# A change to a kernel

A Trainium2 kernel in Tile. Each change is traced through the code before it is run; then its result is given, and at the end why.

## The inputs

The reference program's inputs, by name, type and shape:

~~~text
x: float32 [4, 256, 256]
itok_BxS_13_99985: int32 [4, 256]
ctx_2048: float32 [4, 256, 256]
itok_BxS_0_1023: int32 [4, 256]
mask_BxSx4224_bf0: bool [4, 256, 528]
L0_ffn_gate_w: float32 [256, 768]
L0_ffn_up_w: float32 [256, 768]
L0_ffn_down_w: float32 [768, 256]
L0_ffn_gate_scale: float32 [768]
L0_ffn_up_scale: float32 [768]
L0_ffn_down_scale: float32 [256]
L1_ffn_w1: float32 [704, 256]
L1_ffn_w2: float32 [256, 704]
L1_ffn_w3: float32 [704, 256]
L2_xattn_wq: float32 [256, 256]
L2_xattn_wk: float32 [256, 256]
L2_xattn_wv: float32 [256, 256]
L2_xattn_wo: float32 [256, 256]
L2_ffn_gate_w: float32 [1024, 256]
L2_ffn_gate_b: float32 [1024]
L2_ffn_val_w: float32 [1024, 256]
L2_ffn_val_b: float32 [1024]
L2_ffn_out_w: float32 [256, 1024]
L2_ffn_out_b: float32 [256]
L3_xattn_W_kvc: float32 [256, 64]
L3_xattn_W_dq: float32 [256, 96]
L3_xattn_W_uq: float32 [96, 2048]
L3_xattn_W_qr: float32 [96, 1024]
L3_xattn_W_uk: float32 [64, 2048]
L3_xattn_W_kr: float32 [64, 64]
L3_xattn_W_uv: float32 [64, 2048]
L3_xattn_W_o: float32 [2048, 256]
L3_ffn_gate_w: float32 [256, 64]
L3_ffn_gate_proj_w: float32 [64, 256, 96]
L3_ffn_up_proj_w: float32 [64, 256, 96]
L3_ffn_down_proj_w: float32 [64, 96, 256]
~~~

## The kernel

This version passes the check below. Parts that the changes do not touch are left out, as marked.

~~~python
from contextlib import ExitStack
import numpy as np
import concourse.bacc as bacc
import concourse.bass as bass
import concourse.tile as tile
from concourse import mybir
from concourse._compat import with_exitstack
from concourse.bass_utils import run_bass_kernel_spmd
from concourse.masks import make_identity
F32 = mybir.dt.float32
BF16 = mybir.dt.bfloat16
I32 = mybir.dt.int32
AF = mybir.ActivationFunctionType
ALU = mybir.AluOpType
AX = mybir.AxisListType
P = 128
B, S, D = 4, 256, 256
NTOK = B * S
NT = NTOK // P
CH = 512
NCH = NTOK // CH
TPC = CH // P
LN_EPS = 1e-5
QEPS = 1e-5
ROUND = 1.5 * 2.0**23
# ... lines 26 to 30 left out
H3, HD3, R3, QC3, KVC3, LOOKBACK = 16, 128, 64, 96, 64, 8
NEG = 1e30
E3, I3, K3 = 64, 96, 8
GU_GROUP, DN_GROUP = 4, 8
CAP = 192
RPP = 2 * CAP // P
NROWS = E3 * CAP
NPAIR = NTOK * K3
HW = D + 2
def chunks_of(n):
    return [(i, min(P, n - i)) for i in range(0, n, P)]
@with_exitstack
def model(ctx: ExitStack, tc: tile.TileContext, a: dict, out: bass.AP):
    nc = tc.nc
    PSUM = bass.MemoryType.PSUM
    const = ctx.enter_context(tc.tile_pool(name="const", bufs=1))
    psum = ctx.enter_context(tc.tile_pool(name="psum", bufs=2, space=PSUM))
    small = ctx.enter_context(tc.tile_pool(name="small", bufs=6))
    before_experts = ExitStack()
    stage = before_experts.enter_context(tc.tile_pool(name="stage", bufs=8))
    acts = before_experts.enter_context(tc.tile_pool(name="acts", bufs=2))
    dram = ctx.enter_context(tc.tile_pool(name="dram", bufs=1, space=bass.MemoryType.DRAM))
    def ps_mm(shape, name):
        return psum.tile(shape, F32, tag="mm", name=name, bufs=4)
    def ps_tp(shape, name, dtype=F32):
        return psum.tile(shape, dtype, tag="tp", name=name, bufs=2)
    def ps_acc(shape, name):
        return psum.tile(shape, F32, tag="acc", name=name, bufs=2)
    def staged(parts, cols, name):
        t = stage.tile([P, K3 * HW], F32, tag="stg", name=name)
        return t[:parts, :cols]
    def act2(shape, name, dtype=F32):
        return acts.tile(shape, dtype, tag="act2", name=name, bufs=12)
    def act4(shape, name):
        return acts.tile(shape, F32, tag="act4", name=name, bufs=8)
    def scal(n, name):
        return small.tile([P, n], F32, tag=f"s{n}", name=name)
    xb = [const.tile([P, 2, D], F32, tag=f"x{b}", name=f"x{b}") for b in range(B)]
    def x_t(t):
        return xb[t // 2][:, t % 2, :]
    for b in range(B):
        nc.sync.dma_start(xb[b], a["x"][b].rearrange("(h p) d -> p h d", p=P))
    ctxT = const.tile([P, 2, NTOK], F32, tag="ctxT", name="ctxT")
    nc.scalar.dma_start(ctxT, a["ctxT"].rearrange("(c p) r -> p c r", p=P))
    ids = const.tile([P, 2 * NT], I32, tag="ids", name="ids")
    nc.sync.dma_start(ids, a["ids"])
    ident = const.tile([P, P], F32, tag="ident", name="ident")
    make_identity(nc, ident)
    identb = const.tile([P, P], BF16, tag="identb", name="identb")
    nc.vector.tensor_copy(identb, ident)
    ones = const.tile([P, P], F32, tag="ones", name="ones")
    nc.gpsimd.memset(ones, 1.0)
    mhalf = const.tile([P, 1], F32, tag="mhalf", name="mhalf")
# ... lines 84 to 96 left out
    sc0 = const.tile([P, 12], F32, tag="sc0", name="sc0")
    nc.sync.dma_start(sc0, a["w0_scales"])
    def row_bcast(name, n):
        t = const.tile([P, n], F32, tag=name, name=name)
        nc.sync.dma_start(t, a[name].partition_broadcast(P))
        return t
    dsc0 = row_bcast("w0_dscale", D)
    cx = const.tile([P, NT, D], F32, tag="cx", name="cx")
    nc.sync.dma_start(cx, a["ctx"].rearrange("b (h p) d -> p (b h) d", p=P))
    hs = dram.tile([NROWS, HW], F32, tag="hs", name="hs")
    yd = dram.tile([NPAIR, D], F32, tag="yd", name="yd")
    blank = const.tile([P, HW], F32, tag="blank", name="blank")
# ... lines 109 to 118 left out
    def layernorm(t, pool=None):
        st = small.tile([P, 6], F32, tag="bst", name="bst")
        nc.vector.bn_stats(st, x_t(t))
        mv = scal(2, "mv")
        nc.vector.bn_aggr(mv, st)
        rstd = scal(1, "rstd")
        nc.gpsimd.tensor_scalar(rstd, mv[:, 1:2], LN_EPS, None, ALU.add)
        nc.gpsimd.tensor_tensor(rstd, rstd, mhalf, ALU.pow)
        h = (pool or acts).tile([P, D], F32, tag="h", name="h", bufs=2 if pool else 4)
        nc.vector.tensor_scalar(h, x_t(t), mv[:, 0:1], rstd, ALU.subtract, ALU.mult)
        return h
    def ln_transposed(c):
        hT = act4([P, 2, CH], "hT")
        for k in range(TPC):
            h = layernorm(c * TPC + k)
            tp = ps_tp([P, 2, P], "tp_h")
            for dc in range(2):
                nc.tensor.transpose(tp[:, dc, :], h[:, dc * P : (dc + 1) * P], ident)
            nc.scalar.copy(hT[:, :, k * P : (k + 1) * P], tp)
        return hT
    def add_to_x(t, y):
        nc.vector.tensor_add(x_t(t), y, x_t(t))
    def softmax_rows(e, s, rows, scale):
        nb = scal(rows, "nb")
        nc.vector.tensor_reduce(nb, s, AX.X, ALU.max, negate=True)
        if scale != 1.0:
            nc.gpsimd.tensor_scalar(nb, nb, scale, None, ALU.mult)
        tot = scal(rows, "tot")
        for r in range(rows):
            nc.scalar.activation(
                e[:, r, :], s[:, r, :], AF.Exp, bias=nb[:, r : r + 1], scale=scale,
                accum_out=tot[:, r : r + 1],
            )
        inv = scal(rows, "inv")
        nc.vector.reciprocal(inv, tot)
        for r in range(rows):
            nc.vector.tensor_scalar_mul(e[:, r, :], e[:, r, :], inv[:, r : r + 1])
    def fp8_round(w):
        m = act4(w.shape, "q8")
        nc.vector.tensor_scalar(
            m.bitcast(I32), w.bitcast(I32), 0x7F800000, None, ALU.bitwise_and
        )
        nc.vector.tensor_scalar(m, m, 2.0**-6, 1.5 * 2.0**20, ALU.max, ALU.mult)
        nc.vector.tensor_add(w, w, m)
        nc.vector.tensor_sub(w, w, m)
        nc.vector.tensor_scalar(m, w, 1.1 * 2.0**119, 0.0, ALU.mult, ALU.mult)
        nc.gpsimd.tensor_add(w, w, m)
    def ternary(parts, n_weights, name):
        ab = scal(len(parts), name + "_ab")
        nc.gpsimd.memset(ab, 0.0)
        for k, (w, _) in enumerate(parts):
            nc.vector.tensor_reduce(
                ab[: w.shape[0], k : k + 1], w, AX.X, ALU.add, apply_absolute_value=True
            )
        ps = ps_acc([P, len(parts)], "ps_ab")
        nc.tensor.matmul(ps, ones, ab, start=True, stop=True)
        mean = const.tile([P, 1], F32, tag=name + "_m", name=name + "_m")
        nc.vector.tensor_reduce(mean, ps, AX.X, ALU.add)
        nc.vector.tensor_scalar(mean, mean, 1.0 / n_weights, QEPS, ALU.mult, ALU.max)
        inv = scal(1, name + "_i")
        nc.vector.reciprocal(inv, mean)
        for w, q in parts:
            r = inv[: w.shape[0]]
            nc.vector.tensor_scalar(w, w, r, 1.0, ALU.mult, ALU.min)
            nc.vector.tensor_scalar(w, w, -1.0, ROUND, ALU.max, ALU.add)
            nc.vector.tensor_scalar(q, w, ROUND, None, ALU.subtract)
        return mean
    def quantise(src, n, c_w):
        am = scal(1, "am")
        nc.vector.tensor_reduce(am, src, AX.X, ALU.max, apply_absolute_value=True)
# ... lines 189 to 202 left out
    def transposed_bf16(q, n):
        cs = chunks_of(n)
        tp = ps_tp([P, len(cs), P], "tp_q", BF16)
        qT = act2([P, len(cs), P], "qT", BF16)
        for k, (o, w) in enumerate(cs):
            nc.tensor.transpose(tp[:w, k, :], q[:, o : o + w], identb)
        full = n // P
        nc.scalar.copy(qT[:, :full, :], tp[:, :full, :])
        if n % P:
            nc.scalar.copy(qT[: n % P, full, :], tp[: n % P, full, :])
        return qT
    idf = const.tile([P, 2 * NT], F32, tag="idf", name="idf")
    nc.vector.tensor_copy(idf, ids)
    emask = const.tile([P, E0, NT], F32, tag="emask", name="emask")
# ... lines 217 to 227 left out
    def ctx_rows(dc, b, o, n):
        return ctxT[:, dc, b * S + o : b * S + o + n]
    for c in range(NCH):
        hT = ln_transposed(c)
# ... lines 232 to 275 left out
    for c in range(NCH):
        hT = ln_transposed(c)
# ... lines 278 to 291 left out
        for k in range(TPC):
# ... lines 293 to 298 left out
            ys = acts.tile([P, D], F32, tag="ys", name="ys", bufs=2)
            nc.vector.tensor_mul(ys, y, dsc0)
            nc.gpsimd.tensor_add(x_t(c * TPC + k), ys, x_t(c * TPC + k))
    q1 = [const.tile([P, 2 * I1], BF16, tag=f"q1{k}", name=f"q1{k}") for k in range(2)]
    q12 = const.tile([P, 6 * D], BF16, tag="q12", name="q12")
# ... lines 304 to 375 left out
        for k, (_, w) in enumerate(cs):
# ... lines 377 to 381 left out
    q2 = [const.tile([P, 2 * I2], BF16, tag=f"q2{k}", name=f"q2{k}") for k in range(3)]
    mean2 = [ternary([(st2[k], q2[k])], I2 * D, f"t2{k}") for k in range(3)]
    w3 = {}
    for name, cols in (("w3_kvc", KVC3), ("w3_dq", QC3)):
        w3[name] = const.tile([P, 2, cols], F32, tag=name, name=name)
        nc.sync.dma_start(w3[name], a[name].rearrange("(c p) e -> p c e", p=P))
    for name in ("w3_kr", "w3_krot"):
        w3[name] = const.tile([KVC3, R3], F32, tag=name, name=name)
        nc.sync.dma_start(w3[name], a[name])
    rope = const.tile([P, 2, S], F32, tag="rope", name="rope")
    nc.sync.dma_start(rope[KVC3:, :, :], a["rope"])
    wq3 = staged(QC3, H3 * P, "wq3").rearrange("c (h k) -> c h k", h=H3)
    nc.sync.dma_start(wq3[:, :, KVC3:], a["w3_qr"].rearrange("c (h r) -> c h r", h=H3))
    wrot3 = const.tile([QC3, H3, R3], F32, tag="wrot3", name="wrot3")
    nc.sync.dma_start(wrot3, a["w3_qrot"].rearrange("c (h r) -> c h r", h=H3))
# ... lines 397 to 410 left out
    gate3 = const.tile([P, 2, E3], F32, tag="gate3", name="gate3")
    nc.sync.dma_start(gate3, a["w3_gate"].rearrange("(c p) e -> p c e", p=P))
    for c in range(NCH):
        hT = ln_transposed(c)
# ... lines 415 to 436 left out
        for bb in range(CH // S):
# ... lines 438 to 473 left out
    for t in range(NT):
# ... lines 475 to 500 left out
        ys = acts.tile([P, D], F32, tag="ys", name="ys", bufs=2)
        nc.vector.scalar_tensor_tensor(ys, y, ko, b2o, ALU.mult, ALU.add)
        nc.gpsimd.tensor_add(x_t(t), ys, x_t(t))
    for g in range(2):
        ps = ps_mm([QC3, 8, KVC3], "ps_A")
# ... lines 506 to 509 left out
        nc.vector.tensor_copy(wq3[:, g * 8 : (g + 1) * 8, :KVC3], ps)
    bo3 = staged(P, H3 // 2 * D, "bo3").rearrange("p (h e) -> p h e", h=H3 // 2)
    for hp in range(H3 // 2):
        ps = ps_acc([P, D], "ps_B")
# ... lines 514 to 520 left out
    kcat = const.tile([P, NTOK], F32, tag="kcat", name="kcat")
    kvc = const.tile([P, NT, KVC3], F32, tag="kvc", name="kvc")
    lat, rot = slice(0, KVC3), slice(KVC3, P)
    def rotated(dst, raw, turned):
        parts = []
        for k, src in enumerate((raw, turned)):
            t = act2([P, CH // S, S], "rt")
            nc.vector.tensor_mul(
                t[rot],
                src[rot, :].rearrange("p (b s) -> p b s", s=S),
                rope[rot, k, :].unsqueeze(1).to_broadcast([R3, CH // S, S]),
            )
            parts.append(t)
        nc.gpsimd.tensor_add(dst.rearrange("p (b s) -> p b s", s=S), parts[0][rot], parts[1][rot])
    for c in range(NCH):
        cols = slice(c * CH, (c + 1) * CH)
        ps = ps_mm([P, CH], "ps_kv")
        for dc in range(2):
            nc.tensor.matmul(
                ps[lat, :], w3["w3_kvc"][:, dc, :], ctxT[:, dc, cols], start=dc == 0, stop=dc == 1
            )
        nc.scalar.copy(kcat[lat, cols], ps[lat, :])
        raw, turned = ps_mm([P, CH], "ps_kr"), ps_mm([P, CH], "ps_kt")
        nc.tensor.matmul(raw[rot, :], w3["w3_kr"], kcat[lat, cols], start=True, stop=True)
        nc.tensor.matmul(turned[rot, :], w3["w3_krot"], kcat[lat, cols], start=True, stop=True)
        rotated(kcat[rot, cols], raw, turned)
    for t in range(NT):
        ps = ps_acc([P, KVC3], "ps_kvc")
        for dc in range(2):
            nc.tensor.matmul(
                ps, ctxT[:, dc, t * P : (t + 1) * P], w3["w3_kvc"][:, dc, :],
                start=dc == 0, stop=dc == 1,
            )
        nc.vector.tensor_copy(kvc[:, t, :], ps)
    kpos_i = const.tile([P, S], I32, tag="kpos_i", name="kpos_i")
    nc.gpsimd.iota(kpos_i, pattern=[[1, S]], base=0, channel_multiplier=0)
    kpos = const.tile([P, S], F32, tag="kpos", name="kpos")
    nc.vector.tensor_copy(kpos, kpos_i)
    wmask = staged(P, NT * S, "wmask").rearrange("p (t k) -> p t k", t=NT)
    for t in range(NT):
        d = acts.tile([P, S], F32, tag="ys", name="d", bufs=2)
        nc.vector.tensor_scalar(d, kpos, idf[:, NT + t : NT + t + 1], None, ALU.subtract)
        m = wmask[:, t, :]
        nc.vector.tensor_scalar(m, d, 0.0, None, ALU.is_le)
        nc.vector.scalar_tensor_tensor(m, d, float(-LOOKBACK), m, ALU.is_ge, ALU.mult)
        nc.vector.tensor_scalar(m, m, 1.0, NEG, ALU.subtract, ALU.mult)
    for c in range(NCH):
        hT = ln_transposed(c)
        ps = ps_mm([QC3, CH], "ps_qc")
        for dc in range(2):
            nc.tensor.matmul(
                ps, w3["w3_dq"][:, dc, :], hT[:, dc, :], start=dc == 0, stop=dc == 1
            )
        qc = act2([QC3, CH], "qc")
        nc.scalar.copy(qc, ps)
        uT = [act4([P, 2, CH], "uT") for _ in range(H3 // 4)]
        for hd in range(H3):
            raw, turned = ps_mm([P, CH], "ps_q"), ps_mm([P, CH], "ps_qt")
            nc.tensor.matmul(raw, wq3[:, hd, :], qc, start=True, stop=True)
            nc.tensor.matmul(turned[rot, :], wrot3[:, hd, :], qc, start=True, stop=True)
            qcat = act2([P, CH], "qcat")
            nc.scalar.copy(qcat[lat, :], raw[lat, :])
            rotated(qcat[rot, :], raw, turned)
            ur = slice((hd % 2) * KVC3, (hd % 2 + 1) * KVC3)
            for bb in range(CH // S):
                b, o = c * (CH // S) + bb, bb * S
                s = ps_mm([P, 2, S], "ps_s3")
                for qt in range(2):
                    nc.tensor.matmul(
                        s[:, qt, :], qcat[:, o + qt * P : o + (qt + 1) * P],
                        kcat[:, b * S : (b + 1) * S], start=True, stop=True,
                    )
                e = act2([P, 2, S], "e3")
                nc.vector.scalar_tensor_tensor(
                    e, s, (HD3 + R3) ** -0.5, wmask[:, 2 * b : 2 * b + 2, :], ALU.mult, ALU.add
                )
                softmax_rows(e, e, 2, 1.0)
                tp = ps_tp([P, 2, S], "tp_e3")
                for kc in range(2):
                    for qt in range(2):
                        nc.tensor.transpose(
                            tp[:, kc, qt * P : (qt + 1) * P], e[:, qt, kc * P : (kc + 1) * P], ident
                        )
                eT = act2([P, 2, S], "eT3")
                nc.scalar.copy(eT, tp)
                pu = ps_acc([P, S], "ps_u3")
                for kc in range(2):
                    nc.tensor.matmul(
                        pu[ur, :], kvc[:, 2 * b + kc, :], eT[:, kc, :], start=kc == 0, stop=kc == 1
                    )
                nc.scalar.copy(uT[hd // 4][ur, hd // 2 % 2, o : o + S], pu[ur, :])
        for k in range(TPC):
            y = ps_acc([P, D], "ps_y")
            for hp in range(H3 // 2):
                nc.tensor.matmul(
                    y, uT[hp // 2][:, hp % 2, k * P : (k + 1) * P], bo3[:, hp, :],
                    start=hp == 0, stop=hp == H3 // 2 - 1,
                )
            add_to_x(c * TPC + k, y)
    tri = const.tile([P, P], BF16, tag="tri", name="tri")
# ... lines 621 to 623 left out
        channel_multiplier=-1,
    )
    onesb = const.tile([P, P], BF16, tag="onesb", name="onesb")
    nc.gpsimd.memset(onesb, 1.0)
    first_i = const.tile([P, E3], I32, tag="first_i", name="first_i")
    nc.gpsimd.iota(first_i, pattern=[[-CAP, E3]], base=NROWS, channel_multiplier=0)
    first = const.tile([P, E3], F32, tag="first", name="first")
    nc.vector.tensor_copy(first, first_i)
    sel = const.tile([P, NT, E3], BF16, tag="sel", name="sel")
    rwo = const.tile([P, NT, E3], F32, tag="rwo", name="rwo")
    slots = const.tile([P, NT, K3], I32, tag="slots", name="slots")
    over = const.tile([P, NT], F32, tag="over", name="over")
    puts = []
    for c in range(NCH):
        hT = act4([P, 2, CH], "hT")
        for k in range(TPC):
            t = c * TPC + k
            h = layernorm(t)
            tp = ps_tp([P, 2, P], "tp_h")
            for dc in range(2):
                nc.tensor.transpose(tp[:, dc, :], h[:, dc * P : (dc + 1) * P], ident)
            nc.scalar.copy(hT[:, :, k * P : (k + 1) * P], tp)
            ps = ps_acc([P, E3], "ps_l")
            for dc in range(2):
                nc.tensor.matmul(
                    ps, hT[:, dc, k * P : (k + 1) * P], gate3[:, dc, :],
                    start=dc == 0, stop=dc == 1,
                )
            lg = acts.tile([P, E3], F32, tag="lg", name="lg", bufs=2)
            nc.vector.tensor_copy(lg, ps)
            top = scal(K3, "top")
            nc.vector.max(top, lg)
            rest = acts.tile([P, E3], F32, tag="rest", name="rest", bufs=2)
            nc.vector.match_replace(rest, top, lg, -3.0e38)
            nc.vector.tensor_tensor(sel[:, t, :], rest, lg, ALU.not_equal)
            pos = ps_acc([P, E3], "ps_pos")
            for u in range(t + 1):
                nc.tensor.matmul(
                    pos, onesb if u < t else tri, sel[:, u, :], start=u == 0, stop=u == t
                )
            ok = acts.tile([P, E3], F32, tag="ok", name="ok", bufs=2)
            nc.vector.scalar_tensor_tensor(ok, pos, float(CAP), sel[:, t, :], ALU.is_lt, ALU.mult)
            v = acts.tile([P, E3], F32, tag="v", name="v", bufs=2)
# ... lines 667 to 673 left out
            nb = scal(1, "nb1")
            nc.vector.tensor_scalar(nb, top[:, 0:1], -1.0, None, ALU.mult)
            nc.scalar.activation(lg, lg, AF.Exp, bias=nb)
# ... lines 677 to 682 left out
            nc.vector.tensor_sub(rwo[:, t, :], lg, ok)
            nc.vector.tensor_reduce(over[:, t : t + 1], rwo[:, t, :], AX.X, ALU.max)
            eq = act2([P, K3, E3], "eq")
# ... lines 686 to 690 left out
            hx = staged(P, K3 * HW, "hx").rearrange("p (j d) -> p j d", j=K3)
            nc.gpsimd.iota(
                hx[:, :, D : D + 1].bitcast(I32), pattern=[[1, K3], [0, 1]], base=t * P * K3,
                channel_multiplier=K3,
            )
            nc.scalar.copy(hx[:, :, :D], h.unsqueeze(1).to_broadcast([P, K3, D]))
            nc.vector.tensor_reduce(hx[:, :, D + 1], eq, AX.X, ALU.add)
            for j in range(K3):
                put = nc.gpsimd.indirect_dma_start(
                    out=hs[:, :],
                    out_offset=bass.IndirectOffsetOnAxis(ap=slots[:, t, j : j + 1], axis=0),
                    in_=hx[:, j, :], in_offset=None, bounds_check=NROWS - 1, oob_is_err=False,
# ... lines 703 to 705 left out
                puts.append(put.ins)
    before_experts.close()
    moe = ctx.enter_context(tc.tile_pool(name="moe", bufs=2, reuse_waits="tile"))
    def moe_tile(shape, tag, bufs):
        return moe.tile(shape, F32, tag=tag, name=tag, bufs=bufs)
    backs = []
    for p in range(E3 // 2):
# ... lines 713 to 719 left out
        rows = slice(e * CAP, (e + 2) * CAP)
        hb = moe_tile([P, RPP, HW], "hb", 4)
        ld = nc.sync.dma_start(
            hb.rearrange("p j d -> p (j d)"), hs[rows, :].rearrange("(p j) d -> p (j d)", p=P)
        )
        for put in puts:
            tc.add_manual_dep(
                ld.ins, put.name,
                mybir.DependencyInfo(mybir.DependencyClass.Sync, mybir.DependencyReason.DATA),
                reason="the table is whole",
            )
        hbT = moe_tile([P, 2, RPP, P], "hbT", 2)
        for dc in range(2):
# ... lines 733 to 736 left out
        pg, pu = ps_mm([I3, 2, RPP, P // 2], "ps_g3"), ps_mm([I3, 2, RPP, P // 2], "ps_u3")
        for k, ps in enumerate((pg, pu)):
# ... lines 739 to 775 left out
    ps = ps_acc([P, NT], "ps_over")
    nc.tensor.matmul(ps, ones, over, start=True, stop=True)
    left = scal(1, "left")
    nc.vector.tensor_reduce(left, ps, AX.X, ALU.add)
    left_i = small.tile([P, 1], I32, tag="left_i", name="left_i", bufs=1)
    nc.vector.tensor_scalar(left_i, left, 0.0, None, ALU.is_gt)
    rv = nc.values_load(left_i[0:1, 0:1], min_val=0, max_val=1)
    with tc.If(rv > 0):
        hTs = [moe_tile([P, 2, CH], "hT_left", 2) for _ in range(NCH)]
        for t in range(NT):
            h = layernorm(t, moe)
# ... lines 787 to 813 left out
    for t in range(NT):
        gat = moe_tile([P, K3, D], "gat", 3)
        ld = nc.sync.dma_start(
            gat, yd[t * P * K3 : (t + 1) * P * K3, :].rearrange("(p j) d -> p j d", p=P)
        )
        for back in backs:
            tc.add_manual_dep(
# ... lines 821 to 833 left out
def finish(nc, xb, out):
    for b in range(B):
        nc.sync.dma_start(out[b].rearrange("(h p) d -> p h d", p=P), xb[b])
def rope_tables():
    half = R3 // 2
    inv = (1.0 / np.float32(10000.0) ** (np.arange(half, dtype=np.float32) / np.float32(half)))
    ang = np.arange(S, dtype=np.float32)[None, :] * inv.astype(np.float32)[:, None]
    cos, sin = np.cos(ang), np.sin(ang)
    return np.stack(
        [np.concatenate([cos, cos]), np.concatenate([-sin, sin])], axis=1
    ).astype(np.float32)
def halves_swapped(w, n):
    r, c = w.shape
    return w.reshape(r, c // n, 2, n // 2)[:, :, ::-1].reshape(r, c)
def by_head_transposed(w, n_heads):
    return w.reshape(w.shape[0], n_heads, -1).transpose(2, 1, 0)
def laid_out(i):
    by_tile = lambda v: v.reshape(NT, P).T
    cols = lambda v: v.reshape(-1, P).T
    gu = np.stack([i["L3_ffn_gate_proj_w"], i["L3_ffn_up_proj_w"]])
    arrays = {
# ... lines 855 to 880 left out
        "w3_qr": i["L3_xattn_W_qr"],
        "w3_qrot": halves_swapped(i["L3_xattn_W_qr"], R3),
# ... lines 883 to 892 left out
def kernel(**inputs):
# ... lines 894 to 896 left out
    for name, v in arrays.items():
        in_map[f"in_{name}"] = v
        aps[name] = nc.dram_tensor(
            f"in_{name}", v.shape, mybir.dt.from_np(v.dtype), kind="ExternalInput"
        ).ap()
    out = nc.dram_tensor("out", (B, S, D), F32, kind="ExternalOutput").ap()
# ... lines 903 to 907 left out
~~~

## The check

Each version is built for the chip and then run in the instruction-level simulator with its race detector on. The run must end, and the outputs must be finite and agree with the reference within bounds. A version can fail by a data race, a semaphore race, a deadlock, NaN or inf, wrong values, a read of memory that it has not written, or a refusal by the build. The simulator fills memory that was never written with NaN and refuses most reads of bytes that still belong to an earlier tile. Tile gives a tile its slot at its first write; tiles of one tag take their slots in the order in which the code first writes them, while other ready work may be reordered; a deadlock over slots is found when the kernel is built.

## Change 1, to the kernel above

~~~diff
--- before.py
+++ after.py
@@ -1,4 +1,5 @@
 from contextlib import ExitStack
+from functools import partial
 import numpy as np
 import concourse.bacc as bacc
 import concourse.bass as bass
@@ -31,6 +32,7 @@
 H3, HD3, R3, QC3, KVC3, LOOKBACK = 16, 128, 64, 96, 64, 8
 NEG = 1e30
 E3, I3, K3 = 64, 96, 8
+ORDERED = {mybir.EngineType.PE, mybir.EngineType.DVE, mybir.EngineType.Activation}
 GU_GROUP, DN_GROUP = 4, 8
 CAP = 192
 RPP = 2 * CAP // P
@@ -48,7 +50,8 @@
     small = ctx.enter_context(tc.tile_pool(name="small", bufs=6))
     before_experts = ExitStack()
     stage = before_experts.enter_context(tc.tile_pool(name="stage", bufs=8))
-    acts = before_experts.enter_context(tc.tile_pool(name="acts", bufs=2))
+    before_attention = before_experts.enter_context(ExitStack())
+    acts = before_attention.enter_context(tc.tile_pool(name="acts", bufs=2))
     dram = ctx.enter_context(tc.tile_pool(name="dram", bufs=1, space=bass.MemoryType.DRAM))
     def ps_mm(shape, name):
         return psum.tile(shape, F32, tag="mm", name=name, bufs=4)
@@ -116,7 +119,7 @@
         hs[:, :].rearrange("(p j) d -> p j d", p=P),
         blank.unsqueeze(1).to_broadcast([P, NROWS // P, HW]),
     )
-    def layernorm(t, pool=None):
+    def layernorm(t, pool=None, bufs=4):
         st = small.tile([P, 6], F32, tag="bst", name="bst")
         nc.vector.bn_stats(st, x_t(t))
         mv = scal(2, "mv")
@@ -124,7 +127,7 @@
         rstd = scal(1, "rstd")
         nc.gpsimd.tensor_scalar(rstd, mv[:, 1:2], LN_EPS, None, ALU.add)
         nc.gpsimd.tensor_tensor(rstd, rstd, mhalf, ALU.pow)
-        h = (pool or acts).tile([P, D], F32, tag="h", name="h", bufs=2 if pool else 4)
+        h = (pool or acts).tile([P, D], F32, tag="h", name="h", bufs=bufs)
         nc.vector.tensor_scalar(h, x_t(t), mv[:, 0:1], rstd, ALU.subtract, ALU.mult)
         return h
     def ln_transposed(c):
@@ -382,18 +385,24 @@
     q2 = [const.tile([P, 2 * I2], BF16, tag=f"q2{k}", name=f"q2{k}") for k in range(3)]
     mean2 = [ternary([(st2[k], q2[k])], I2 * D, f"t2{k}") for k in range(3)]
     w3 = {}
-    for name, cols in (("w3_kvc", KVC3), ("w3_dq", QC3)):
-        w3[name] = const.tile([P, 2, cols], F32, tag=name, name=name)
-        nc.sync.dma_start(w3[name], a[name].rearrange("(c p) e -> p c e", p=P))
+    w3["w3_dq"] = const.tile([P, 2, QC3], F32, tag="w3_dq", name="w3_dq")
+    nc.sync.dma_start(w3["w3_dq"], a["w3_dq"].rearrange("(c p) e -> p c e", p=P))
+    w3["w3_kvc"] = const.tile([P, 2, 2, KVC3], F32, tag="w3_kvc", name="w3_kvc")
+    for i in range(2):
+        nc.sync.dma_start(
+            w3["w3_kvc"][:, :, i, :], a["w3_kvc"].rearrange("(c p) e -> p c e", p=P)
+        )
     for name in ("w3_kr", "w3_krot"):
-        w3[name] = const.tile([KVC3, R3], F32, tag=name, name=name)
-        nc.sync.dma_start(w3[name], a[name])
+        w3[name] = const.tile([KVC3, 2, R3], F32, tag=name, name=name)
+        for i in range(2):
+            nc.sync.dma_start(w3[name][:, i, :], a[name])
     rope = const.tile([P, 2, S], F32, tag="rope", name="rope")
-    nc.sync.dma_start(rope[KVC3:, :, :], a["rope"])
-    wq3 = staged(QC3, H3 * P, "wq3").rearrange("c (h k) -> c h k", h=H3)
-    nc.sync.dma_start(wq3[:, :, KVC3:], a["w3_qr"].rearrange("c (h r) -> c h r", h=H3))
-    wrot3 = const.tile([QC3, H3, R3], F32, tag="wrot3", name="wrot3")
-    nc.sync.dma_start(wrot3, a["w3_qrot"].rearrange("c (h r) -> c h r", h=H3))
+    for i in range(2):
+        nc.sync.dma_start(rope[i * R3 : (i + 1) * R3, :, :], a["rope"])
+    wq3 = staged(QC3, 2 * H3 * R3, "wq3").rearrange("c (k h) -> c k h", k=2)
+    nc.sync.dma_start(wq3[:, 1, :], a["w3_qr"])
+    wrot3 = const.tile([QC3, H3 * R3], F32, tag="wrot3", name="wrot3")
+    nc.sync.dma_start(wrot3, a["w3_qrot"])
     uqT = staged(P, H3 * QC3, "w3_uqT").rearrange("p (h c) -> p h c", h=H3)
     nc.sync.dma_start(uqT, a["w3_uqT"])
     kv_st = staged(P, 2 * H3 * KVC3, "w3_ukvT")
@@ -507,7 +516,7 @@
             nc.tensor.matmul(
                 ps[:, k, :], uqT[:, g * 8 + k, :], ukT[:, g * 8 + k, :], start=True, stop=True
             )
-        nc.vector.tensor_copy(wq3[:, g * 8 : (g + 1) * 8, :KVC3], ps)
+        nc.vector.tensor_copy(wq3[:, 0, g * CH : (g + 1) * CH], ps)
     bo3 = staged(P, H3 // 2 * D, "bo3").rearrange("p (h e) -> p h e", h=H3 // 2)
     for hp in range(H3 // 2):
         ps = ps_acc([P, D], "ps_B")
@@ -518,105 +527,68 @@
                 start=True, stop=True,
             )
         nc.scalar.copy(bo3[:, hp, :], ps)
-    kcat = const.tile([P, NTOK], F32, tag="kcat", name="kcat")
-    kvc = const.tile([P, NT, KVC3], F32, tag="kvc", name="kvc")
-    lat, rot = slice(0, KVC3), slice(KVC3, P)
-    def rotated(dst, raw, turned):
-        parts = []
-        for k, src in enumerate((raw, turned)):
-            t = act2([P, CH // S, S], "rt")
-            nc.vector.tensor_mul(
-                t[rot],
-                src[rot, :].rearrange("p (b s) -> p b s", s=S),
-                rope[rot, k, :].unsqueeze(1).to_broadcast([R3, CH // S, S]),
-            )
-            parts.append(t)
-        nc.gpsimd.tensor_add(dst.rearrange("p (b s) -> p b s", s=S), parts[0][rot], parts[1][rot])
+    keys3 = staged(P, 2 * NTOK, "keys3").rearrange("p (i s) -> p i s", i=2)
+    kvc = const.tile([P, NT, KVC3 + 1], F32, tag="kvc", name="kvc")
+    lower, upper = slice(0, KVC3), slice(KVC3, P)
+    def latent(dst, ps):
+        nc.scalar.copy(dst[lower, 0], ps[lower])
+        nc.scalar.copy(dst[upper, 1], ps[upper])
+    def turn(ps, k, pool, tag, bufs):
+        t = pool.tile([P, 2, S], F32, tag=tag, name="rt", bufs=bufs)
+        nc.vector.tensor_mul(t, ps, rope[:, k, :].unsqueeze(1).to_broadcast([P, 2, S]))
+        return t
+    def rotated(dst, parts):
+        nc.gpsimd.tensor_add(dst[lower, 1], parts[0][lower], parts[1][lower])
+        nc.gpsimd.tensor_add(dst[upper, 0], parts[0][upper], parts[1][upper])
     for c in range(NCH):
         cols = slice(c * CH, (c + 1) * CH)
         ps = ps_mm([P, CH], "ps_kv")
         for dc in range(2):
             nc.tensor.matmul(
-                ps[lat, :], w3["w3_kvc"][:, dc, :], ctxT[:, dc, cols], start=dc == 0, stop=dc == 1
-            )
-        nc.scalar.copy(kcat[lat, cols], ps[lat, :])
-        raw, turned = ps_mm([P, CH], "ps_kr"), ps_mm([P, CH], "ps_kt")
-        nc.tensor.matmul(raw[rot, :], w3["w3_kr"], kcat[lat, cols], start=True, stop=True)
-        nc.tensor.matmul(turned[rot, :], w3["w3_krot"], kcat[lat, cols], start=True, stop=True)
-        rotated(kcat[rot, cols], raw, turned)
+                ps, w3["w3_kvc"][:, dc].rearrange("p i e -> p (i e)"), ctxT[:, dc, cols],
+                start=dc == 0, stop=dc == 1,
+            )
+        latent(keys3[:, :, cols], ps)
+        raw, turned = ps_mm([P, 2, S], "ps_kr"), ps_mm([P, 2, S], "ps_kt")
+        for ps, w in ((raw, w3["w3_kr"]), (turned, w3["w3_krot"])):
+            nc.tensor.matmul(
+                ps, w.rearrange("p i e -> p (i e)"), keys3[lower, 0, cols], start=True, stop=True
+            )
+        rotated(
+            keys3[:, :, cols].rearrange("p i (b s) -> p i b s", b=2),
+            [turn(ps, k, acts, "act2", 12) for k, ps in enumerate((raw, turned))],
+        )
     for t in range(NT):
         ps = ps_acc([P, KVC3], "ps_kvc")
         for dc in range(2):
             nc.tensor.matmul(
-                ps, ctxT[:, dc, t * P : (t + 1) * P], w3["w3_kvc"][:, dc, :],
+                ps, ctxT[:, dc, t * P : (t + 1) * P], w3["w3_kvc"][:, dc, 0, :],
                 start=dc == 0, stop=dc == 1,
             )
-        nc.vector.tensor_copy(kvc[:, t, :], ps)
+        nc.vector.tensor_copy(kvc[:, t, :KVC3], ps)
+    nc.gpsimd.memset(kvc[:, :, KVC3 :], 1.0)
     kpos_i = const.tile([P, S], I32, tag="kpos_i", name="kpos_i")
     nc.gpsimd.iota(kpos_i, pattern=[[1, S]], base=0, channel_multiplier=0)
     kpos = const.tile([P, S], F32, tag="kpos", name="kpos")
     nc.vector.tensor_copy(kpos, kpos_i)
-    wmask = staged(P, NT * S, "wmask").rearrange("p (t k) -> p t k", t=NT)
+    seg = idf[:, NT:]
+    wmask = const.tile([P, NT, S], BF16, tag="wmask", name="wmask")
     for t in range(NT):
         d = acts.tile([P, S], F32, tag="ys", name="d", bufs=2)
-        nc.vector.tensor_scalar(d, kpos, idf[:, NT + t : NT + t + 1], None, ALU.subtract)
-        m = wmask[:, t, :]
+        nc.vector.tensor_scalar(d, kpos, seg[:, t : t + 1], None, ALU.subtract)
+        m = act2([P, S], "m3")
         nc.vector.tensor_scalar(m, d, 0.0, None, ALU.is_le)
         nc.vector.scalar_tensor_tensor(m, d, float(-LOOKBACK), m, ALU.is_ge, ALU.mult)
-        nc.vector.tensor_scalar(m, m, 1.0, NEG, ALU.subtract, ALU.mult)
-    for c in range(NCH):
-        hT = ln_transposed(c)
-        ps = ps_mm([QC3, CH], "ps_qc")
-        for dc in range(2):
-            nc.tensor.matmul(
-                ps, w3["w3_dq"][:, dc, :], hT[:, dc, :], start=dc == 0, stop=dc == 1
-            )
-        qc = act2([QC3, CH], "qc")
-        nc.scalar.copy(qc, ps)
-        uT = [act4([P, 2, CH], "uT") for _ in range(H3 // 4)]
-        for hd in range(H3):
-            raw, turned = ps_mm([P, CH], "ps_q"), ps_mm([P, CH], "ps_qt")
-            nc.tensor.matmul(raw, wq3[:, hd, :], qc, start=True, stop=True)
-            nc.tensor.matmul(turned[rot, :], wrot3[:, hd, :], qc, start=True, stop=True)
-            qcat = act2([P, CH], "qcat")
-            nc.scalar.copy(qcat[lat, :], raw[lat, :])
-            rotated(qcat[rot, :], raw, turned)
-            ur = slice((hd % 2) * KVC3, (hd % 2 + 1) * KVC3)
-            for bb in range(CH // S):
-                b, o = c * (CH // S) + bb, bb * S
-                s = ps_mm([P, 2, S], "ps_s3")
-                for qt in range(2):
-                    nc.tensor.matmul(
-                        s[:, qt, :], qcat[:, o + qt * P : o + (qt + 1) * P],
-                        kcat[:, b * S : (b + 1) * S], start=True, stop=True,
-                    )
-                e = act2([P, 2, S], "e3")
-                nc.vector.scalar_tensor_tensor(
-                    e, s, (HD3 + R3) ** -0.5, wmask[:, 2 * b : 2 * b + 2, :], ALU.mult, ALU.add
-                )
-                softmax_rows(e, e, 2, 1.0)
-                tp = ps_tp([P, 2, S], "tp_e3")
-                for kc in range(2):
-                    for qt in range(2):
-                        nc.tensor.transpose(
-                            tp[:, kc, qt * P : (qt + 1) * P], e[:, qt, kc * P : (kc + 1) * P], ident
-                        )
-                eT = act2([P, 2, S], "eT3")
-                nc.scalar.copy(eT, tp)
-                pu = ps_acc([P, S], "ps_u3")
-                for kc in range(2):
-                    nc.tensor.matmul(
-                        pu[ur, :], kvc[:, 2 * b + kc, :], eT[:, kc, :], start=kc == 0, stop=kc == 1
-                    )
-                nc.scalar.copy(uT[hd // 4][ur, hd // 2 % 2, o : o + S], pu[ur, :])
-        for k in range(TPC):
-            y = ps_acc([P, D], "ps_y")
-            for hp in range(H3 // 2):
-                nc.tensor.matmul(
-                    y, uT[hp // 2][:, hp % 2, k * P : (k + 1) * P], bo3[:, hp, :],
-                    start=hp == 0, stop=hp == H3 // 2 - 1,
-                )
-            add_to_x(c * TPC + k, y)
+        nc.vector.tensor_scalar(wmask[:, t, :], m, 1.0, NEG, ALU.subtract, ALU.mult)
+    far, below = scal(NT, "far"), scal(NT, "below0")
+    nc.vector.tensor_scalar(below, seg, 0.0, None, ALU.is_lt)
+    nc.vector.scalar_tensor_tensor(far, seg, float(P - 1), below, ALU.is_gt, ALU.add)
+    ps = ps_acc([P, NT], "ps_far")
+    nc.tensor.matmul(ps, ones, far, start=True, stop=True)
+    n_far = scal(1, "n_far")
+    nc.vector.tensor_reduce(n_far, ps, AX.X, ALU.add)
+    far_i = small.tile([P, 1], I32, tag="far_i", name="far_i", bufs=1)
+    nc.vector.tensor_scalar(far_i, n_far, 0.0, None, ALU.is_gt)
     tri = const.tile([P, P], BF16, tag="tri", name="tri")
     nc.gpsimd.memset(tri, 1.0)
     nc.gpsimd.affine_select(
@@ -633,37 +605,177 @@
     rwo = const.tile([P, NT, E3], F32, tag="rwo", name="rwo")
     slots = const.tile([P, NT, K3], I32, tag="slots", name="slots")
     over = const.tile([P, NT], F32, tag="over", name="over")
-    puts = []
-    for c in range(NCH):
-        hT = act4([P, 2, CH], "hT")
-        for k in range(TPC):
-            t = c * TPC + k
-            h = layernorm(t)
-            tp = ps_tp([P, 2, P], "tp_h")
-            for dc in range(2):
-                nc.tensor.transpose(tp[:, dc, :], h[:, dc * P : (dc + 1) * P], ident)
-            nc.scalar.copy(hT[:, :, k * P : (k + 1) * P], tp)
-            ps = ps_acc([P, E3], "ps_l")
+    before_attention.close()
+    att = before_experts.enter_context(tc.tile_pool(name="att", bufs=2))
+    def att_tile(shape, tag, bufs=2):
+        return att.tile(shape, F32, tag=tag, name=tag, bufs=bufs)
+    class Queries:
+        def __init__(self, b):
+            self.b = b
+        def norm(self):
+            self.h = [layernorm(2 * self.b + k, att, 3) for k in range(2)]
+        def transpose(self):
+            self.hT = att_tile([P, 2, S], "hT")
+            for k, h in enumerate(self.h):
+                nc.scalar.copy(self.hT[:, :, k * P : (k + 1) * P], transposed(h))
+        def down(self):
+            ps = ps_mm([QC3, S], "ps_qc")
             for dc in range(2):
                 nc.tensor.matmul(
-                    ps, hT[:, dc, k * P : (k + 1) * P], gate3[:, dc, :],
-                    start=dc == 0, stop=dc == 1,
-                )
-            lg = acts.tile([P, E3], F32, tag="lg", name="lg", bufs=2)
-            nc.vector.tensor_copy(lg, ps)
+                    ps, w3["w3_dq"][:, dc, :], self.hT[:, dc, :], start=dc == 0, stop=dc == 1
+                )
+            self.qc = att_tile([QC3, S], "qc")
+            nc.scalar.copy(self.qc, ps)
+        def product(self, w, g, name):
+            ps = ps_mm([P, 2, S], name)
+            for k in range(2):
+                hp = 2 * g + k
+                nc.tensor.matmul(
+                    ps[:, k, :], w[:, hp * P : (hp + 1) * P], self.qc, start=True, stop=True
+                )
+            return ps
+        def first(self, g):
+            self.lat, self.raw = self.product(wq3[:, 0], g, "ps_ql"), self.product(wq3[:, 1], g, "ps_qr")
+        def first_out(self, g):
+            if g == 0:
+                self.q = [
+                    staged(P, H3 // 2 * S, f"q{i}").rearrange("p (h s) -> p h s", h=H3 // 2)
+                    for i in range(2)
+                ]
+            for i, r in enumerate((lower, upper)):
+                nc.scalar.copy(self.q[i][r, 2 * g : 2 * g + 2, :], self.lat[r])
+            self.parts = [turn(self.raw, 0, att, "rt", 4)]
+        def second(self, g):
+            self.turned = self.product(wrot3, g, "ps_qt")
+        def second_out(self, g):
+            self.parts.append(turn(self.turned, 1, att, "rt", 4))
+            for i, r in ((1, lower), (0, upper)):
+                nc.gpsimd.tensor_add(
+                    self.q[i][r, 2 * g : 2 * g + 2, :], self.parts[0][r], self.parts[1][r]
+                )
+    def transposed(h):
+        tp = ps_tp([P, 2, P], "tp_h")
+        for dc in range(2):
+            nc.tensor.transpose(tp[:, dc, :], h[:, dc * P : (dc + 1) * P], ident)
+        return tp
+    class Unit:
+        def __init__(self, nk, t, first, n, tail):
+            self.nk, self.t, self.first, self.n, self.tail = nk, t, first, n, tail
+        def scores(self, queries):
+            q = slice(self.t % 2 * P, (self.t % 2 + 1) * P)
+            b, n = self.t // 2, self.nk * P
+            self.s = ps_mm([P, self.n, n], "ps_s3")
+            nc.tensor.matmul(
+                self.s, identb, wmask[:, self.t, :n].unsqueeze(1).to_broadcast([P, self.n, n]),
+                start=True, stop=False,
+            )
+            for k in range(self.n):
+                hd = self.first + k
+                nc.tensor.matmul(
+                    self.s[:, k, :], queries.q[hd % 2][:, hd // 2, q],
+                    keys3[:, hd % 2, b * S : b * S + n], start=False, stop=k == self.n - 1,
+                )
+        def shift(self):
+            shape = [P, self.n, self.nk * P]
+            nm = scal(self.n, "nm")
+            nc.vector.tensor_reduce(nm, self.s, AX.X, ALU.max, negate=True)
+            self.e = att_tile(shape, "e3", 4)
+            nc.vector.tensor_tensor(self.e, self.s, nm.unsqueeze(2).to_broadcast(shape), ALU.add)
+        def exp(self):
+            nc.scalar.activation(self.e, self.e, AF.Exp, scale=(HD3 + R3) ** -0.5)
+        def transpose(self):
+            self.tp = ps_tp([P, self.n, self.nk, P], "tp_e3")
+            for k in range(self.n):
+                for kc in range(self.nk):
+                    nc.tensor.transpose(
+                        self.tp[:, k, kc, :], self.e[:, k, kc * P : (kc + 1) * P], ident
+                    )
+        def evict(self):
+            self.eT = att_tile([P, self.n, self.nk, P], "eT3", 3)
+            nc.scalar.copy(self.eT, self.tp)
+        def values(self):
+            self.u = ps_acc([P, self.n, KVC3 + 1], "ps_u3")
+            for k in range(self.n):
+                for kc in range(self.nk):
+                    nc.tensor.matmul(
+                        self.u[:, k, :], self.eT[:, k, kc, :], kvc[:, self.t // 2 * 2 + kc, :],
+                        start=kc == 0, stop=kc == self.nk - 1,
+                    )
+        def divide(self):
+            if self.first == 0:
+                self.tail.ut = att_tile([P, H3, KVC3], "ut")
+            inv = scal(self.n, "inv3")
+            nc.vector.reciprocal(inv, self.u[:, :, KVC3])
+            nc.vector.tensor_tensor(
+                self.tail.ut[:, self.first : self.first + self.n, :], self.u[:, :, :KVC3],
+                inv.unsqueeze(2).to_broadcast([P, self.n, KVC3]), ALU.mult,
+            )
+    class Tail:
+        def __init__(self, t):
+            self.t = t
+        def transpose(self):
+            self.tp = []
+            for g in range(2):
+                tp = ps_mm([P, 4, P], "tp_u3")
+                for k in range(4):
+                    hp = 4 * g + k
+                    nc.tensor.transpose(
+                        tp[:, k, :],
+                        self.ut[:, 2 * hp : 2 * hp + 2, :].rearrange("p h e -> p (h e)"), ident,
+                    )
+                self.tp.append(tp)
+        def evict(self):
+            self.uT = att_tile([P, H3 // 2, P], "uT")
+            for g, tp in enumerate(self.tp):
+                nc.scalar.copy(self.uT[:, 4 * g : 4 * g + 4, :], tp)
+        def out(self):
+            self.y = ps_mm([P, D], "ps_y")
+            for hp in range(H3 // 2):
+                nc.tensor.matmul(
+                    self.y, self.uT[:, hp, :], bo3[:, hp, :], start=hp == 0, stop=hp == H3 // 2 - 1
+                )
+        def add(self):
+            add_to_x(self.t, self.y)
+            self.h = layernorm(self.t, att, 3)
+        def rows(self):
+            self.hx = att_tile([P, K3, HW], "hx", 1)
+            nc.gpsimd.iota(
+                self.hx[:, :, D : D + 1].bitcast(I32), pattern=[[1, K3], [0, 1]],
+                base=self.t * P * K3, channel_multiplier=K3,
+            )
+            nc.scalar.copy(self.hx[:, :, :D], self.h.unsqueeze(1).to_broadcast([P, K3, D]))
+        def turn(self):
+            self.hT = att_tile([P, 2, P], "hTr")
+            nc.scalar.copy(self.hT, transposed(self.h))
+        def logits(self):
+            self.l = ps_mm([P, E3], "ps_l")
+            for dc in range(2):
+                nc.tensor.matmul(
+                    self.l, self.hT[:, dc, :], gate3[:, dc, :], start=dc == 0, stop=dc == 1
+                )
+        def choose(self):
+            lg = self.lg = att_tile([P, E3], "lg")
+            nc.vector.tensor_copy(lg, self.l)
             top = scal(K3, "top")
             nc.vector.max(top, lg)
-            rest = acts.tile([P, E3], F32, tag="rest", name="rest", bufs=2)
+            rest = att_tile([P, E3], "rest")
             nc.vector.match_replace(rest, top, lg, -3.0e38)
-            nc.vector.tensor_tensor(sel[:, t, :], rest, lg, ALU.not_equal)
-            pos = ps_acc([P, E3], "ps_pos")
-            for u in range(t + 1):
+            nc.vector.tensor_tensor(sel[:, self.t, :], rest, lg, ALU.not_equal)
+            nb = scal(1, "nb1")
+            nc.vector.tensor_scalar(nb, top[:, 0:1], -1.0, None, ALU.mult)
+            nc.scalar.activation(lg, lg, AF.Exp, bias=nb)
+        def count(self):
+            self.pos = ps_mm([P, E3], "ps_pos")
+            for u in range(self.t + 1):
                 nc.tensor.matmul(
-                    pos, onesb if u < t else tri, sel[:, u, :], start=u == 0, stop=u == t
-                )
-            ok = acts.tile([P, E3], F32, tag="ok", name="ok", bufs=2)
+                    self.pos, onesb if u < self.t else tri, sel[:, u, :],
+                    start=u == 0, stop=u == self.t,
+                )
+        def put(self):
+            t, lg, pos = self.t, self.lg, self.pos
+            ok = att_tile([P, E3], "ok")
             nc.vector.scalar_tensor_tensor(ok, pos, float(CAP), sel[:, t, :], ALU.is_lt, ALU.mult)
-            v = acts.tile([P, E3], F32, tag="v", name="v", bufs=2)
+            v = att_tile([P, E3], "v")
             nc.vector.tensor_sub(v, first, pos)
             nc.vector.tensor_mul(v, v, ok)
             v8 = scal(K3, "v8")
@@ -671,39 +783,85 @@
             nc.vector.tensor_scalar(
                 slots[:, t, :], v8, -1.0, float(NROWS), ALU.mult, ALU.add
             )
-            nb = scal(1, "nb1")
-            nc.vector.tensor_scalar(nb, top[:, 0:1], -1.0, None, ALU.mult)
-            nc.scalar.activation(lg, lg, AF.Exp, bias=nb)
             nc.vector.tensor_mul(lg, lg, sel[:, t, :])
             tot = scal(1, "tot1")
             nc.vector.tensor_reduce(tot, lg, AX.X, ALU.add)
             nc.vector.reciprocal(tot, tot)
             nc.vector.tensor_scalar_mul(lg, lg, tot)
             nc.vector.tensor_mul(ok, lg, ok)
-            nc.vector.tensor_sub(rwo[:, t, :], lg, ok)
-            nc.vector.tensor_reduce(over[:, t : t + 1], rwo[:, t, :], AX.X, ALU.max)
-            eq = act2([P, K3, E3], "eq")
+            eq = att_tile([P, K3, E3], "eq")
             nc.vector.tensor_tensor(
                 eq, v.unsqueeze(1).to_broadcast([P, K3, E3]),
                 v8.unsqueeze(2).to_broadcast([P, K3, E3]), ALU.is_equal,
             )
             nc.vector.tensor_mul(eq, eq, ok.unsqueeze(1).to_broadcast([P, K3, E3]))
-            hx = staged(P, K3 * HW, "hx").rearrange("p (j d) -> p j d", j=K3)
-            nc.gpsimd.iota(
-                hx[:, :, D : D + 1].bitcast(I32), pattern=[[1, K3], [0, 1]], base=t * P * K3,
-                channel_multiplier=K3,
-            )
-            nc.scalar.copy(hx[:, :, :D], h.unsqueeze(1).to_broadcast([P, K3, D]))
-            nc.vector.tensor_reduce(hx[:, :, D + 1], eq, AX.X, ALU.add)
+            nc.vector.tensor_reduce(self.hx[:, :, D + 1], eq, AX.X, ALU.add)
+            nc.vector.tensor_sub(rwo[:, t, :], lg, ok)
+            nc.vector.tensor_reduce(over[:, t : t + 1], rwo[:, t, :], AX.X, ALU.max)
             for j in range(K3):
                 put = nc.gpsimd.indirect_dma_start(
                     out=hs[:, :],
                     out_offset=bass.IndirectOffsetOnAxis(ap=slots[:, t, j : j + 1], axis=0),
-                    in_=hx[:, j, :], in_offset=None, bounds_check=NROWS - 1, oob_is_err=False,
+                    in_=self.hx[:, j, :], in_offset=None, bounds_check=NROWS - 1, oob_is_err=False,
                 )
                 tc.declare_no_dep(put.ins, group="put", reason="distinct rows")
                 tc.add_to_no_dep_group("put", put.ins)
-                puts.append(put.ins)
+    def attend(nk, queries):
+        n = 4 // nk
+        upt = H3 // n
+        todo = {}
+        def at(step, slot, f, *args):
+            todo.setdefault((step, slot), []).append(partial(f, *args))
+        for t in range(NT):
+            if t % 2 == 0:
+                b = t // 2
+                z = 2 * (b - 1) * upt
+                if b:
+                    queries = Queries(b)
+                    at(z - 3, 50, queries.norm)
+                    at(z - 2, 50, queries.transpose)
+                    at(z - 1, 50, queries.down)
+                for g in range(4):
+                    s = z + g // 2 * upt + g % 2 * upt // 4 if b else g * nk - 2
+                    at(s, 46, queries.first, g)
+                    at(s, 56, queries.first_out, g)
+                    at(s, 65, queries.second, g)
+                    at(s + 1, 9, queries.second_out, g)
+            tail = Tail(t)
+            for g in range(upt):
+                u = Unit(nk, t, g * n, n, tail)
+                s = t * upt + g
+                at(s - 1, 30, u.scores, queries)
+                at(s, 20, u.shift)
+                at(s, 25, u.exp)
+                at(s + 1, 10, u.transpose)
+                at(s + 1, 15, u.evict)
+                at(s + 1, 40, u.values)
+                at(s + 2, 5, u.divide)
+            s = (t + 1) * upt
+            at(s + 2, 50, tail.transpose)
+            at(s + 2, 55, tail.evict)
+            at(s + 3, 50, tail.out)
+            at(s + 4, 8, tail.add)
+            at(s + 5, 35, tail.turn)
+            at(s + 5, 60, tail.rows)
+            at(s + 6, 35, tail.logits)
+            at(s + 6, 50, tail.choose)
+            at(s + 7, 35, tail.count)
+            at(s + 7, 50, tail.put)
+        with tc.manual_schedule(engines=ORDERED):
+            for key in sorted(todo):
+                for f in todo[key]:
+                    f()
+    queries = Queries(0)
+    queries.norm()
+    queries.transpose()
+    queries.down()
+    rv = nc.values_load(far_i[0:1, 0:1], min_val=0, max_val=1)
+    with tc.If(rv == 0) as cmp:
+        attend(1, queries)
+    with cmp.Else():
+        attend(2, queries)
     before_experts.close()
     moe = ctx.enter_context(tc.tile_pool(name="moe", bufs=2, reuse_waits="tile"))
     def moe_tile(shape, tag, bufs):
@@ -719,15 +877,9 @@
             nc.sync.dma_start(gu, a["w3_gu"][:, e : e + GU_GROUP, :, :])
         rows = slice(e * CAP, (e + 2) * CAP)
         hb = moe_tile([P, RPP, HW], "hb", 4)
-        ld = nc.sync.dma_start(
+        nc.sync.dma_start(
             hb.rearrange("p j d -> p (j d)"), hs[rows, :].rearrange("(p j) d -> p (j d)", p=P)
         )
-        for put in puts:
-            tc.add_manual_dep(
-                ld.ins, put.name,
-                mybir.DependencyInfo(mybir.DependencyClass.Sync, mybir.DependencyReason.DATA),
-                reason="the table is whole",
-            )
         hbT = moe_tile([P, 2, RPP, P], "hbT", 2)
         for dc in range(2):
             tp = ps_tp([P, RPP, P], "tp_hb")
@@ -783,7 +935,7 @@
     with tc.If(rv > 0):
         hTs = [moe_tile([P, 2, CH], "hT_left", 2) for _ in range(NCH)]
         for t in range(NT):
-            h = layernorm(t, moe)
+            h = layernorm(t, moe, 1)
             tp = ps_tp([P, 2, P], "tp_h")
             for dc in range(2):
                 nc.tensor.transpose(tp[:, dc, :], h[:, dc * P : (dc + 1) * P], ident)
@@ -878,8 +1030,8 @@
         "w3_dq": i["L3_xattn_W_dq"],
         "w3_kr": i["L3_xattn_W_kr"],
         "w3_krot": halves_swapped(i["L3_xattn_W_kr"], R3),
-        "w3_qr": i["L3_xattn_W_qr"],
-        "w3_qrot": halves_swapped(i["L3_xattn_W_qr"], R3),
+        "w3_qr": halves_swapped(i["L3_xattn_W_qr"], 2 * R3),
+        "w3_qrot": halves_swapped(halves_swapped(i["L3_xattn_W_qr"], R3), 2 * R3),
         "w3_uqT": by_head_transposed(i["L3_xattn_W_uq"], H3),
         "w3_ukT": by_head_transposed(i["L3_xattn_W_uk"], H3),
         "w3_uvT": by_head_transposed(i["L3_xattn_W_uv"], H3),
~~~

### Trace

1. Hunks in order.
 - Import `partial`; `ORDERED` names PE, DVE, Activation.
 - `acts` gets its own stack, `before_attention`.
 - `layernorm` takes `bufs`.
 - `w3_kvc`, `w3_kr`, `w3_krot`, `rope` are held twice; `wq3` becomes [96, 2, 1024], `wrot3` [96, 1024].
 - The A product is copied to `wq3[:, 0, ...]`.
 - `keys3` (tag stg) replaces `kcat`; `kvc` gains column 64; `wmask` becomes a BF16 const.
 - `far_i` selects `attend(1)` or `attend(2)`.
 - `acts` closes and `att` opens; `Queries`, `Unit`, `Tail` replace the attention and router loops under `manual_schedule`.
 - The manual edges from `puts` to the `hb` load go.
 - The leftover `layernorm` gets 1 buffer; the host swaps `w3_qr` and `w3_qrot` by 128 columns.

2. Do head halves agree? KVC3 = R3 = 64. `w3_kvc` twice gives latent on rows 0-63 and 64-127. `latent` writes `dst[lower, 0]` and `dst[upper, 1]`; `rotated` writes `dst[lower, 1]` and `dst[upper, 0]`. So `keys3[:, 0]` is latent then rope, and `keys3[:, 1]` is rope then latent. For pair hp, `wq3[:, 0]` gives the even head below and the odd above. `halves_swapped(..., 2 * R3)` swaps 64-column halves, so the rope product has odd below, even above. `for i, r in ((1, lower), (0, upper))` puts odd rope in `q[1]` lower and even rope in `q[0]` upper. This matches `keys3[:, hd % 2]`. All 128 rows of both arrays are written; `rope` is loaded at rows 0-63 and 64-127.

3. Copy `wq3[:, 0, g * CH : ...]` from `ps`: g=0 columns 0-511, g=1 512-1023, each from [96, 8, 64] = 512 values. The order h, e is the wanted one. The destination is 2-D against a 3-D source; counts agree, and the printed lines show no rule that refuses this. The same holds for the matmul into `ps_kr` [P, 2, S] from 512 columns. A residual build risk stays.

4. Score accumulation. The opener `identb` times broadcast `wmask`, `start=True`, covers n*nk*128 = 512 fp32, exactly one bank. By the Trainium skill's PSUM page `first_mm` clears the bank's bits and sets those written; the head matmuls, `start=False`, then add on set bits. Masked entries are about -1e30 and absorb the score; open entries are 0 + s. `shift` subtracts the row maximum, then Exp scales by 192**-0.5: masked goes to 0, and a row with everything masked becomes uniform, as before. No inf arises.

5. Is one key block enough for nk=1? `far` counts positions > 127 or < 0. With none, every allowed key lies in 0..127 and key = position is allowed, so no row is empty. Otherwise nk=2 covers all 256. The `ones` matmul sums over partitions and the reduce over tiles, so row 0 of `far_i` sees every token.

6. Values: `eT[:, k, kc, :]` is [key, query], `kvc` has 65 columns, and column 64 is memset to 1.0 before use. `u[:, k, 64]` is the denominator. Groups in the bank are consecutive, so a later start clears bits only after the earlier group ended. `ut` [P, 16, 64]: pair hp flattens to 128 columns, whose transposed row (hd%2)*64+e is the `bo3` row order.

7. Time order for nk=1 (n=4, upt=4). Batch 0 products run at steps -2, -1, 0, 1, with `second_out` one step later at slot 9. Unit 0 scores at (-1, 30), needing heads 0-3, finished at (-1, 9). Unit 1 scores at (0, 30), ready at (0, 9). nk=2: products at -2, 0, 2, 4; unit 2 scores at (1, 30), ready at (1, 9). Batch b>=1 finishes before step 2b*upt. `norm` for b is at z-3, long before `tail.add` touches its x.

8. PSUM tag mm, 4 slots; tags tp and acc hold 2 each, 8 banks in all. Step 0 slot 46 holds `ps_s3` and `ps_ql`, `ps_qr` for batches 0 and 1: five tiles. Can the fifth get a slot? PE waits; batch 0's `first_out` on ACT and DVE needs only the first pair, and nothing ahead of it on those engines needs the fifth. A slot frees. This holds if the manual order is kept per engine.

9. The nk=2 worst case is step 10: s3, ql, qr, then `tp_u3` twice at slot 50, with `evict` at 55 and `first_out` at 56. ACT sits in `evict` on the second tp, so it cannot free ql. DVE, however, next runs `turn(self.raw, ...)`, needing only qr and one of four `rt` slots; qr frees and the second tp proceeds. No cycle closes. For nk=1, products fall on steps 0 or 1 mod 4 and tail transposes on 2 mod 4; `choose` precedes the transposes at slot 50 by insertion, so s3, l, tp, tp is four at most.

10. SBUF slots. stg, 8: `wq3`, `bo3`, `keys3` plus q of two batches = 7; q of batch 2 starts at (2*upt, 56), after batch 0's last scores at step 2*upt-2. h, 3: the tail's one plus two from `norm` at step 1 mod 4 makes 3. `ut`, 2: t+1 starts at slot 5 while t ends at slot 50. `hx`, 1: `put` at s+7 precedes the next `rows` at s+5+upt >= s+9. All fit.

11. Space: const gains `wmask` 4096, `w3_kvc` 512, kr/krot 512, `kvc` 32, and loses `kcat` 4096. `att` is about 63 KiB; before the change `acts` held at least 24+32+4+2+2 KiB. Growth is small.

12. Router: `count(t)` follows `choose(t)` and reads `sel` 0..t. `eq` multiplies by `ok`, which stays unchanged before `rwo`. Moving Exp earlier is safe, as `sel` was already taken from raw `lg`.

13. Removed waits. Puts are mutually exempt through `declare_no_dep`, and each writes `hs[:, :]`; the load reads `hs[rows, :]`. Does it wait for all 64 puts? The Trainium skill's DMA page says DMAs are unordered except by completion semaphores. The group exempts put against put, not the load. The puts now lie inside `tc.If`, a discrete unit, and the load outside. Whether leaving the unit waits for every DMA is not printed; no line demonstrates a missed edge. This is the riskiest access.

14. Later users: `acts` has no printed use after closing; `layernorm` gets `att` or `moe`. The leftover `h` with one slot is read by transposes before the next. Both branches rebuild `queries.q` at g == 0, so Else does not inherit the first branch's tiles.

15. Weighing: layouts, bits, slots and order close. Open are the load of `hs` behind the conditional, resting on the tracked read after write across the `tc.If` unit, and the mixed-rank copies. Neither shows a failure, so the expectation is that the version passes, with a race over `hs` the next candidate.

Verdict before the run: it passes the check (chance of passing: 66 in 100).

### Result

The version passed the check. It also gave the right result on a Trainium2 chip.

## Why change 1 passed

A near version deadlocked:

~~~text
DeadlockException: Deadlock detected!
Tile hx_4529 (needed by I-4530, InstIota from kernel.py::742) is waiting for a slot of tag 'hx' (without tag= or offset=, a tile's tag is its name) of pool 'att' (bufs=1); all of that tag's slots are held by hx_4273.
Tile q1_4220 (needed by I-4222, InstTensorCopy from kernel.py::646) is waiting for a slot of tag 'stg' of pool 'stage' (bufs=8); all of that tag's slots are held by bo3_3526, keys3_3559, q0_3742, q0_3878, q0_4219, q1_3743, q1_3879, wq3_2371.
If the tiles on a line above must be live at the same time, raise bufs= for their tag or give some of them another tag.
  line 1060, in kernel: with tile.TileContext(nc) as tc:
~~~

From that version to this one:

~~~diff
--- before.py
+++ after.py
@@ -816,16 +816,16 @@
             if t % 2 == 0:
                 b = t // 2
+                z = 2 * (b - 1) * upt
                 if b:
                     queries = Queries(b)
-                    z = 2 * (b - 1) * upt
                     at(z - 3, 50, queries.norm)
                     at(z - 2, 50, queries.transpose)
                     at(z - 1, 50, queries.down)
-                    for g in range(4):
-                        s = z + g // 2 * upt + g % 2 * upt // 4
-                        at(s, 46, queries.first, g)
-                        at(s, 56, queries.first_out, g)
-                        at(s, 65, queries.second, g)
-                        at(s + 1, 9, queries.second_out, g)
+                for g in range(4):
+                    s = z + g // 2 * upt + g % 2 * upt // 4 if b else g * nk - 2
+                    at(s, 46, queries.first, g)
+                    at(s, 56, queries.first_out, g)
+                    at(s, 65, queries.second, g)
+                    at(s + 1, 9, queries.second_out, g)
             tail = Tail(t)
             for g in range(upt):
@@ -858,9 +858,4 @@
     queries.transpose()
     queries.down()
-    for g in range(4):
-        queries.first(g)
-        queries.first_out(g)
-        queries.second(g)
-        queries.second_out(g)
     rv = nc.values_load(far_i[0:1, 0:1], min_val=0, max_val=1)
     with tc.If(rv == 0) as cmp:
~~~

The place that separates the two versions is the `stg` tag with 8 slots. `wq3`, `bo3` and `keys3` stay live for all of attention, leaving five slots. Each batch's `self.q` takes two, and batch b+1 is written while batch b is still read. That makes 3 + 4 = 7.

The line that keeps it so is `s = z + g // 2 * upt + g % 2 * upt // 4 if b else g * nk - 2`. With the `for g in range(4)` loop outside `if b:`, batch 0's products are scheduled inside `attend`. `if g == 0:` then creates fresh `self.q` tiles in each branch, so the first branch's pair can be released after its last scores, at step `2 * upt - 2`. Batch 2 first writes its pair at step `2 * upt`, slot 56.

The near version called `queries.first_out(g)` before `tc.If`. Both branches then read that one pair, so it stays held through the first branch for the `Else`. The message lists exactly `wq3_2371`, `bo3_3526`, `keys3_3559`, `q0_3742`, `q1_3743`, `q0_3878`, `q1_3879` and `q0_4219`: eight holders, with `q1_4220` waiting for a ninth. The message gives the holders; the reason the first pair is held comes from the code. The `hx_4529` wait behind `hx_4273` is likely a consequence of the same stall, since both versions schedule `put` and `rows` alike.

The trace in hindsight. The forecast was right. Step 10 decided it, counting 7 of 8 `stg` slots, together with step 14, "Else does not inherit the first branch's tiles", which is what the near version broke. The trace did not link the two.

Step 9 is false in "For nk=1, products fall on steps 0 or 1 mod 4": batch 0's are at -2, -1, 0, 1, so the first two fall on 2 and 3. This is harmless, as the first tail transposes come at step 6. Step 9 also leaves out that `evict`'s first copy frees a slot for the second `tp_u3`.

The pass settles that the build accepts the mixed-rank copies of step 3, and that the race detector found nothing on `hs` in step 13. Step 13's doubt rested on unprinted behaviour of the builder.

To carry over. When work moves across a `tc.If` whose two branches share a tile written before it, count that tile as held through the whole of both branches, and add it to the peak of its tag inside each branch.
